# A change to a kernel

A Trainium2 kernel in raw Bass. Each change is traced through the code before it is run; then its result is given, and at the end why.

## The kernel

This version passes the check below. Parts that the changes do not touch are left out, as marked.

~~~python
from contextlib import ExitStack
import concourse.bass as bass
from concourse import mybir
P = 128
F32 = mybir.dt.float32
BF16 = mybir.dt.bfloat16
I32 = mybir.dt.int32
U16 = mybir.dt.uint16
NOWHERE = 65535
ALU = mybir.AluOpType
ACT = mybir.ActivationFunctionType
AX = mybir.AxisListType
CREDIT = 16
FAR = 1000000
BIG = 1e30
EPS = 1e-5
ACT_SET = "natural_log_exp_and_others"
def gnn_kernel(nc, x, src, dst, edge_attr, Ws0, Wn0, b0, Ws1, Wn1, b1, Wq, bq, Wk, bk, Wv, bv, We, be,
               Wskip, bskip, ln_g, ln_b, Wlin, blin, out):
    N, D = x.shape
    E = src.shape[0]
    HC = Wq.shape[1]
    H = HC // D
    SCALE = float(D) ** -0.5
    R = 4
    BLK = R * P
    NBLK = -(-N // BLK)
    NT = -(-E // P)
    TAIL = E - (NT - 1) * P
    TILES = 104
    assert TILES >= NT + 3 and TILES >= NBLK + 3 and D == P and H == 4
    SUP = TILES // R
    RED = -(-N // P)
    SLOTS = (SUP - 1) * BLK
    GT, LAG, XT, XD = 7, 10, 12, 20
    x1_tab = nc.dram_tensor("x1_tab", [N + SLOTS, D], F32).ap()
    h1e_tab = nc.dram_tensor("h1e_tab", [SLOTS, D], F32).ap()
    cut_m = nc.dram_tensor("cut_m", [NT * H, 4], F32).ap()
    unused = nc.dram_tensor("unused", [17 * BLK, D], F32).ap()
    redirect = nc.dram_tensor("redirect", [RED * P, 1], I32).ap()
    with ExitStack() as ctx:
        def sb(name, shape, dt=F32):
            return ctx.enter_context(nc.sbuf_tensor(name, shape, dt))
        def bank(name):
            return ctx.enter_context(nc.psum_tensor(name, [P, 512], F32))
        def sem(name):
            return ctx.enter_context(nc.semaphore(name))
        ident = sb("ident", [P, P])
        dst_row = sb("dst_row", [P, TILES * P], U16)
        Ws0_s, Wn0_s, Ws1_s, Wn1_s = (sb(n, [P, D]) for n in ("Ws0_s", "Wn0_s", "Ws1_s", "Wn1_s"))
        Wv_s, We_s, Wskip_s = (sb(n, [P, HC]) for n in ("Wv_s", "We_s", "Wskip_s"))
# ... lines 52 to 64 left out
        crow = sb("crow", [P, D])
# ... lines 66 to 68 left out
        SRC, DST, REP, EID = range(4)
# ... lines 70 to 80 left out
        ROWS = SLOTS // P
# ... lines 82 to 85 left out
        def carve(n):
            a = carve_at[0]
            carve_at[0] += n
            assert carve_at[0] <= 2 * ROWS * P
            return big[:, a:a + n]
# ... lines 91 to 127 left out
        b_nm3 = carve(4)
        b_small_end = carve_at[0]
        carve_at[0] = 0
        d_ea = [carve(D) for _ in range(4)]
        d_x1s = [carve(D) for _ in range(4)]
        d_x1d = [carve(D) for _ in range(XD)]
        d_xT = [carve(3 * D) for _ in range(XT)]
        d_same = [carve(P) for _ in range(2)]
        d_al, d_at = carve(H * NT), carve(H * NT)
        d_sel = carve(H * TILES)
        d_vex = carve(HC)
# ... lines 139 to 159 left out
        f_x1, f_x1c, f_z, f_z1, f_t, f_sum, f_out = (carve(D) for _ in range(7))
        def head_tail(t, at):
            return t.rearrange("p (h c) -> p h c", h=H)[:, :, at]
        d_end = carve_at[0]
        a_xs = [sb(f"a_xs{k}", [P, R, D]) for k in range(4)]
        a_same = [sb(f"a_same{k}", [P, R, P]) for k in range(2)]
        a_xsT, a_mnT, a_h1dT, a_xdT = (sb(n, [P, BLK]) for n in ("a_xsT", "a_mnT", "a_h1dT", "a_xdT"))
        a_rows = [sb(f"a_rows{k}", [P, R, D]) for k in range(2)]
        a_colT, a_colH = sb("a_colT", [P, P]), sb("a_colH", [P, P])
        a_colR = sb("a_colR", [P, 2 * P])
        a_st = sb("a_st", [P, 96])
        pb = [bank(f"pb{i}") for i in range(8)]
# ... lines 172 to 177 left out
        def step(name):
            if name not in steps:
                steps[name] = phase_scope[0].enter_context(nc.semaphore(name))
            return steps[name]
        def turn_end(it, ago=0):
            return it + (CREDIT + 1 - ago)
        def made(lags, name, it, lag):
            return turn_end(it, lag - lags[name])
        def freed(lags, name, it, lag, buffers):
            return turn_end(it, lag + buffers - lags[name])
        def landed(n):
            return n * 16 + 16
        def wait_apart(eng, s, value):
            eng.wait_ge(s, value)
            eng.sem_inc(s_passed, 1)
        def credit(eng, names):
            for n in names.split():
                eng.sem_inc(step(n), CREDIT)
# ... lines 196 to 203 left out
        dma_r = [sem(f"dma_r{k}") for k in range(2)]
        dma_c = [sem(f"dma_c{k}") for k in range(4)]
        dma_cr, dma_gc = ([sem(f"{n}{k}") for k in range(2)] for n in ("dma_cr", "dma_gc"))
        dma_ea, dma_xs, dma_xd, dma_co = ([sem(f"{n}{k}") for k in range(4)]
                                          for n in ("dma_ea", "dma_xs", "dma_xd", "dma_co"))
        dma_cs = [sem(f"dma_cs{k}") for k in range(8)]
        dma_f, dma_fx, dma_fo = sem("dma_f"), sem("dma_fx"), sem("dma_fo")
# ... lines 211 to 214 left out
        LOADS = []
# ... lines 216 to 219 left out
            def ld(o, i):
                LOADS.append(1)
                sp.dma_start(o, i).then_inc(s_ld, 16)
# ... lines 223 to 248 left out
        def gather_src(g, s):
            for r in range(min(R, NT - R * s)):
                g.indirect_dma_start(out=a_xs[s % 4][:, r, :], out_offset=None, in_=x,
                                     in_offset=bass.IndirectOffsetOnAxis(ap=idx[:, SRC, R * s + r:R * s + r + 1], axis=0),
                                     bounds_check=N - 1, oob_is_err=False).then_inc(dma_a[s % 4], 16)
# ... lines 254 to 284 left out
        NLOADS = 7 + 3 + 3 + 7 + 7 + 3 + 3
        vi = [0]
        pi = [0]
        def vdone(ins):
            vi[0] += 1
            ins.then_inc(s_sv, 1)
            return vi[0]
        def pdone(ins):
            pi[0] += 1
            ins.then_inc(s_sp, 1)
            return pi[0]
# ... lines 296 to 302 left out
            def w(n):
                pe.wait_ge(s_sv, vm[n])
# ... lines 305 to 332 left out
            def sum_heads(o, lhs, rhs):
                for h in range(H):
                    t = pe.matmul(o, lhs(h), rhs(h), start=(h == 0), stop=(h == H - 1))
                return t
# ... lines 337 to 354 left out
            def d(name, ins):
                ins.then_inc(s_sv, 1)
                count[0] += 1
                assert vm[name] == count[0], name
            def w(n):
                v.wait_ge(s_sv, vm[n])
            def p(n):
                v.wait_ge(s_sp, pm[n])
# ... lines 363 to 402 left out
            def less_mean(n, b, o, at, bias):
                p(n)
                v.tensor_reduce(col_s[:, at:at + 4], pb[b][:].rearrange("p (h d) -> p h d", h=H), AX.X, ALU.add)
                v.drain()
                v.scalar_tensor_tensor(out=col_s[:, at + 4:at + 8], in0=col_s[:, at:at + 4], scalar=1.0 / D,
                                       in1=vshare[:, bias:bias + 4], op0=ALU.mult, op1=ALU.subtract)
                v.drain()
                for h in range(H):
                    t = v.tensor_scalar(o[:, h, :], pb[b][:, h * P:(h + 1) * P], col_s[:, at + 4 + h:at + 5 + h], None,
                                        ALU.subtract)
                d(n, t)
# ... lines 414 to 488 left out
            d("crow", v.tensor_tensor(crow[:], pb[7][:, P:2 * P], set_b[:, D:2 * D], ALU.add))
# ... lines 490 to 497 left out
        PT, PH, PY, PMG = pb[0], pb[1], (pb[2], pb[3]), ((pb[4], pb[5]), (pb[6], pb[7]))
        last_base = N - BLK
        def base_of(j):
            return min(j * BLK, last_base)
        def rows_of(t, b):
            if isinstance(b, int):
                return t[b:b + BLK, :].rearrange("(p r) d -> p (r d)", r=R)
            return t[bass.ds(b, BLK), :].rearrange("(p r) d -> p (r d)", r=R)
        B_LAG = dict(b_pxT=0, b_xT=0, b_ph=0, b_h1=0, b_py=1, b_s1=1, b_bn1=1, b_x1=1, b_px1T=2, b_x1T=2, b_pmg=2,
                     b_x1c=2, b_vs=3, b_var=3, b_z=3, b_e=4, b_t=4, b_w=4, b_s2=5, b_bn2=5, b_nm3=5, b_o=6)
        AHEAD = 2
# ... lines 509 to 511 left out
            def ghost():
                ghosts[0] += 1
                return unused[(ghosts[0] - 1) * BLK:ghosts[0] * BLK, :].rearrange("(p r) d -> p (r d)", r=R)
            def turn(it, u, load, x1_at, out_at, before_x1=None, before_out=None):
                if load is not None:
                    sp.wait_ge(step("b_pxT"), freed(B_LAG, "b_pxT", it, -AHEAD, 4))
                    sp.dma_start(b_x[(u + AHEAD) % 4], load).then_inc(dma_ld[(u + AHEAD) % 4], 16)
                sp.wait_ge(step("b_o"), made(B_LAG, "b_o", it, out_lag))
                if before_out:
                    sp.wait_ge(before_out[0], landed(before_out[1]))
                sp.dma_start(out_at, b_o[u % 2]).then_inc(dma_st[u], 16)
                sp.wait_ge(step("b_x1"), made(B_LAG, "b_x1", it, x1_lag))
                if before_x1:
                    sp.wait_ge(before_x1[0], landed(before_x1[1]))
                sp.dma_start(x1_at, b_x1[(u - x1_lag) % 4]).then_inc(dma_st1[u], 16)
            def edge_turn(it):
                def place(t, j):
                    return rows_of(t, base_of(j)) if 0 <= j < NBLK else ghost()
                n = ((it - 1) % 4, (it - 1) // 4 + 1)
                turn(it, it % 4, rows_of(x, base_of(it + AHEAD)) if it + AHEAD < TILES else None,
                     place(x1_tab, it - x1_lag), place(out, it - out_lag),
                     (dma_st1[n[0]], n[1]) if it - x1_lag == NBLK - 1 else None,
                     (dma_st[n[0]], n[1]) if it - out_lag == NBLK - 1 else None)
# ... lines 535 to 582 left out
        def mv(t):
            return t.rearrange("p (r s) -> p r s", s=2)
# ... lines 585 to 676 left out
            def x1c(it, u):
                g.wait_ge(step("b_x1"), made(B_LAG, "b_x1", it, 2))
                g.wait_ge(step("b_z"), freed(B_LAG, "b_z", it, 2, 2))
                g.tensor_tensor(b_x1c[u % 2].rearrange("p (r d) -> p r d", r=R),
                                b_x1[(u - 2) % 4].rearrange("p (r d) -> p r d", r=R),
                                cl[:].rearrange("p (a d) -> p a d", a=1).to_broadcast([P, R, D]),
                                ALU.add).then_inc(step("b_x1c"), 1)
            def node_row(t):
                where = idx[:, DST, t:t + 1] if t < NT else tail_i[:, 0:1]
                g.indirect_dma_start(out=ypart[:, t, :], out_offset=None, in_=x,
                                     in_offset=bass.IndirectOffsetOnAxis(ap=where, axis=0),
                                     bounds_check=N - 1, oob_is_err=False).then_inc(dma_y[t % 4], 16)
            def redirect_rows(where, rows, k):
                g.indirect_dma_start(out=redirect, out_offset=bass.IndirectOffsetOnAxis(ap=where, axis=0), in_=rows,
                                     in_offset=None, bounds_check=N - 1, oob_is_err=False).then_inc(dma_p[k], 16)
# ... lines 692 to 728 left out
        NG = NT // R + 1
        LAST = NG - 1
        assert NT % R == 2 and NG * BLK <= SLOTS
        def after(eng, name, j):
            if not isinstance(j, int) or j >= 0:
                eng.wait_ge(step(name), j + 1)
        def after_apart(eng, name, j):
            if not isinstance(j, int) or j >= 0:
                wait_apart(eng, step(name), j + 1)
        def landed_before(eng, s, n):
            if not isinstance(n, int) or n > 0:
                eng.wait_ge(s, n * 16)
        def blocks(t):
            return t.rearrange("p (r d) -> p r d", r=R)
        def tile_of(t, r):
            return t[:, r * P:(r + 1) * P]
        def four_rows(row):
            return row.rearrange("p (a d) -> p a d", a=1).to_broadcast([P, R, D])
        def run_matrices(v, ph, s):
            after(v, ph + "_pmT", s - 2)
            for r in range(min(R, NT - R * s)):
                t = R * s + r
                m = v.tensor_scalar(a_same[s % 2][:, r, :], dst_row[:, t * P:(t + 1) * P], dst_f[:, t + 1:t + 2],
                                    rdeg[:, t:t + 1], ALU.is_equal, ALU.mult)
            m.then_inc(step(ph + "_mat"), 1)
        def edge_columns(v, ph, s, mT):
            n = min(R, NT - R * s)
            after(v, ph + "_mnT", s)
            v.tensor_copy(a_colT[:, R * s:R * s + n], blocks(mT)[:, 0:n, P - 1])
            v.tensor_copy(a_colH[:, R * s:R * s + n], blocks(mT)[:, 0:n, 0]).then_inc(step(ph + "_col"), 1)
        def split_means(pe, ph, o):
            after(pe, ph + "_col", LAST)
            pe.transpose(pb[1][:, 0:P], a_colT[:], ident[:])
            pe.transpose(pb[1][:, P:2 * P], a_colH[:], ident[:]).then_inc(step(ph + "_pcol"), 1)
            pe.wait_ge(step(ph + "_colR"), 1)
            pe.matmul(o, a_colR[:, 0:P], split_T[:, 1:P + 1], start=True, stop=False)
            pe.matmul(o, a_colR[:, P:2 * P], split_H[:, 1:P + 1], start=False, stop=True).then_inc(step(ph + "_pspl"), 1)
        def split_act(act, ph, o, mT):
            act.wait_ge(step(ph + "_pcol"), 1)
            act.activation(a_colR[:], pb[1][:, 0:2 * P], ACT.Copy).then_inc(step(ph + "_colR"), 1)
            act.wait_ge(step(ph + "_pspl"), 1)
            act.activation(tile_of(mT, NT % R), o, ACT.Copy).then_inc(step(ph + "_spl"), 1)
        def means(pe, s, o, rows):
            for r in range(min(R, NT - R * s)):
                t = pe.matmul(tile_of(o, r), rows(r), a_same[s % 2][:, r, :], start=True, stop=True)
            return t
        def a_pool(g):
            for s in range(4, NG):
                after(g, "a_pmT", s - 4)
                gather_src(g, s)
        def a_dve(v):
            run_matrices(v, "a", 0)
            for s in range(NG + 1):
# ... lines 782 to 785 left out
                if s >= 1:
                    yp = ypart[:, R * (s - 1):R * s, :]
                    after(v, "a_py", s - 1)
                    v.tensor_tensor(yp, blocks(pb[7][:]), yp, ALU.add).then_inc(step("a_yp"), 1)
                    after(v, "a_prow", s - 1)
                    landed_before(v, dma_r[(s - 1) % 2], (s - 1) // 2)
                    v.tensor_tensor(a_rows[(s - 1) % 2][:], blocks(pb[0][:]), four_rows(nb0[:]),
                                    ALU.add).then_inc(step("a_rows"), 1)
                if s < NG:
                    after(v, "a_ph1s", s)
                    v.tensor_tensor(h1s[:, R * s:R * s + R, :], blocks(pb[5][:]), four_rows(nb0[:]),
                                    ALU.max).then_inc(step("a_h1s"), 1)
        def a_act(act):
            for s in range(NG + 1):
# ... lines 800 to 803 left out
                if s < NG:
                    after(act, "a_pxs", s)
                    after(act, "a_ph1s", s - 1)
                    act.activation(a_xsT[:], pb[2][:], ACT.Copy).then_inc(step("a_xsT"), 1)
                    n = min(R, NT - R * s) * P
                    after(act, "a_pmT", s)
                    after(act, "a_ph1d", s - 1)
                    after(act, "a_col", s - 1)
                    act.activation(a_mnT[:, 0:n], pb[4][:, 0:n], ACT.Copy).then_inc(step("a_mnT"), 1)
                    after(act, "a_pxd", s)
                    act.activation(a_xdT[:], pb[3][:], ACT.Copy).then_inc(step("a_xdT"), 1)
                    if s == LAST:
                        split_act(act, "a", tile_of(pb[4], NT % R), a_mnT[:])
        def a_pe(pe):
            for k in range(4):
                pe.wait_ge(dma_y[k], 16 * len(range(k, NT + 1, 4)))
            for s in range(NG + 1):
                if s < NG:
                    pe.wait_ge(dma_a[s % 4], 16 * sum(min(R, NT - R * q) for q in range(s % 4, s + 1, 4)))
                    after(pe, "a_xsT", s - 1)
                    for r in range(R):
# ... lines 825 to 827 left out
                    after(pe, "a_mnT", s - 1)
                    means(pe, s, pb[4], lambda r: a_xs[s % 4][:, r, :]).then_inc(step("a_pmT"), 1)
                if s >= 1:
                    after(pe, "a_h1d", s - 1)
# ... lines 832 to 845 left out
                if s < NG:
# ... lines 847 to 857 left out
                    if s == LAST:
                        pe.wait_ge(step("a_spl"), 1)
                    pe.matmul(pb[6][:], Wn0_s[:], a_mnT[:], start=False, stop=True).then_inc(step("a_ph1d"), 1)
        def store_rows(sp, name, queues, tab, base):
            for s in range(NG):
                after(sp, name, s)
                sp.dma_start(tab[base + s * BLK:base + (s + 1) * BLK, :].rearrange("(r p) d -> p r d", p=P),
                             a_rows[s % 2][:]).then_inc(queues[s % 2], 16)
            for k in range(2):
                sp.wait_ge(queues[k], 16 * len(range(k, NG, 2)))
        def a_sync(sp):
            store_rows(sp, "a_rows", dma_r, h1e_tab, 0)
        def c_pool(g):
            for s in range(NG):
                landed_before(g, dma_c[s % 4], R * (s // 4))
                after(g, "c_pmT", s - 2)
                for r in range(min(R, NT - R * s)):
                    t = R * s + r
                    g.indirect_dma_start(out=h1s[:, t, :], out_offset=None, in_=h1e_tab,
                                         in_offset=bass.IndirectOffsetOnAxis(ap=hidx[:, t:t + 1], axis=0),
                                         bounds_check=SLOTS - 1, oob_is_err=False).then_inc(dma_c[s % 4], 16)
        c_mnT = (a_mnT, a_xsT)
        c_stat = (a_st[:, 0:24], a_st[:, 64:88])
        MT, YB = (pb[2], pb[3]), (pb[4], pb[5])
        def four(j):
            return ypart[:, R * j:R * j + R, :]
        def c_pe(pe):
            for s in range(NG + 1):
                if s < NG:
                    pe.wait_ge(dma_c[s % 4], 16 * sum(min(R, NT - R * q) for q in range(s % 4, s + 1, 4)))
                    after(pe, "c_mat", s)
                    after(pe, "c_mnT", s - 2)
                    means(pe, s, MT[s % 2], lambda r: h1s[:, R * s + r, :]).then_inc(step("c_pmT"), 1)
                    if s == LAST:
                        split_means(pe, "c", tile_of(MT[s % 2], NT % R))
                if s >= 1:
                    j = s - 1
                    after(pe, "c_y", j - 2)
                    after(pe, "c_mnT", j)
                    if j == LAST:
                        pe.wait_ge(step("c_spl"), 1)
                    for r in range(R):
                        t = pe.matmul(tile_of(YB[j % 2], r), tile_of(c_mnT[j % 2], r), Wn1_s[:], start=True, stop=True)
                    t.then_inc(step("c_py"), 1)
        def c_act(act):
            for s in range(NG + 2):
                if s < NG:
                    n = min(R, NT - R * s) * P
                    after(act, "c_pmT", s)
                    after(act, "c_py", s - 2)
                    after(act, "c_col", s - 2)
                    act.activation(c_mnT[s % 2][:, 0:n], MT[s % 2][:, 0:n], ACT.Copy).then_inc(step("c_mnT"), 1)
                if s == LAST:
                    split_act(act, "c", tile_of(MT[s % 2], NT % R), c_mnT[s % 2][:])
                if s >= 2:
                    j = s - 2
                    after(act, "c_bn", j)
                    act.activation(a_st[:, 32:36], mv(a_st[:, 24:32])[:, :, 1], ACT.Ln, bias=eps[:, 0:1]).then_inc(step("c_l"), 1)
                    after(act, "c_l", j)
                    after(act, "c_n0", j - 1)
                    act.activation(a_st[:, 36:40], a_st[:, 32:36], ACT.Exp, scale=-0.5).then_inc(step("c_r"), 1)
                    after(act, "c_nm", j)
                    landed_before(act, dma_cr[j % 2], j // 2)
                    for r in range(R):
                        t = act.activation(a_rows[j % 2][:, r, :], ypart[:, R * j + r, :], ACT.Identity,
                                           scale=a_st[:, 36 + r:37 + r], bias=a_st[:, 40 + r:41 + r])
                    t.then_inc(step("c_x1"), 1)
        def c_dve(v):
            run_matrices(v, "c", 0)
            for s in range(NG + 2):
                if s < NG:
                    if s + 1 < NG:
                        run_matrices(v, "c", s + 1)
                    v.tensor_tensor(four(s), four(s), four_rows(crow[:]), ALU.add).then_inc(step("c_yc"), 1)
                    edge_columns(v, "c", s, c_mnT[s % 2][:])
                if s >= 2:
                    j = s - 2
                    after(v, "c_r", j)
                    v.scalar_tensor_tensor(out=a_st[:, 44:48], in0=mv(a_st[:, 24:32])[:, :, 0], scalar=-1.0,
                                           in1=a_st[:, 36:40], op0=ALU.mult, op1=ALU.mult).then_inc(step("c_n0"), 1)
                    after(v, "c_n0", j)
                    after(v, "c_x1", j - 1)
                    v.tensor_scalar(a_st[:, 40:44], a_st[:, 44:48], 1.0, None, ALU.add).then_inc(step("c_nm"), 1)
                if 1 <= s <= NG:
                    j = s - 1
                    after(v, "c_py", j)
                    after(v, "c_yc", j)
                    v.tensor_tensor(four(j), blocks(YB[j % 2][:]), four(j), ALU.add).then_inc(step("c_y"), 1)
                    after(v, "c_y", j)
                    for r in range(R):
                        t = v.bn_stats(c_stat[j % 2][:, 6 * r:6 * r + 6], ypart[:, R * j + r, :])
                    t.then_inc(step("c_st"), 1)
                    after_apart(v, "c_st", j)
                    after_apart(v, "c_l", j - 1)
                    for r in range(R):
                        t = v.bn_aggr(a_st[:, 24 + 2 * r:26 + 2 * r], c_stat[j % 2][:, 6 * r:6 * r + 6])
                    t.then_inc(step("c_bn"), 1)
        def c_sync(sp):
            store_rows(sp, "c_x1", dma_cr, x1_tab, N)
        TB, OTB, PB, GB, VB, OB0, OB1, LB = pb
        OB = (OB0, OB1)
        LY = LB[:, 0:D]
        MEAN, VAR, RS = 0, 1, 2
        def hs(t, h):
            return t[:, h * D:(h + 1) * D]
        D_TURNS = NT + LAG + 3
        GROUPS = -(-NT // GT)
        def live(j):
            return 0 <= j < NT
        def ends_group(j):
            return live(j) and (j % GT == GT - 1 or j == NT - 1)
        def rows_in(g):
            return H * min(GT, NT - GT * g)
        def saves(k, c, step_, skip):
            return len([j for j in range(k, c + 1, step_) if j != skip]) if c >= k else 0
        def saved(eng, queues, n, c):
            if c >= 0:
                k = c % n
                eng.wait_ge(queues[k], 16 * (saves(k, c, n, NT - 1) + saves(k, c, n, 0)))
        def d_sync(sp):
            def load(j):
                n = TAIL if j == NT - 1 else P
                after(sp, "d_pT", j - 4)
                sp.dma_start(d_ea[j % 4][0:n, :], edge_attr[j * P:j * P + n, :]).then_inc(dma_ea[j % 4], 16)
            def save(c):
                after(sp, "d_on", c)
                if c < NT - 1:
                    sp.dma_start(f_T[c:c + 1, :], d_on[c % 4][P - 1:P, :]).then_inc(dma_co[c % 4], 16)
                    sp.dma_start(f_s[c:c + 1, 0:4], scr[c % 8][P - 1:P, :]).then_inc(dma_cs[c % 8], 16)
                if c > 0:
                    sp.dma_start(f_H[c - 1:c, :], d_on[c % 4][0:1, :]).then_inc(dma_co[c % 4], 16)
                    sp.dma_start(f_s[c - 1:c, 4:8], scr[c % 8][0:1, :]).then_inc(dma_cs[c % 8], 16)
            for j in range(3):
                load(j)
            sp.dma_start(f_x1, x1_tab[N + NT * P:N + NT * P + P, :]).then_inc(dma_fx, 16)
            for it in range(D_TURNS):
                c = it - LAG - 1
                if live(it + 3):
                    load(it + 3)
                if c == 0:
                    sp.wait_ge(step("f_init"), 1)
                if live(c):
                    save(c)
                if ends_group(it - 4):
                    g = (it - 4) // GT
                    n = rows_in(g)
                    after(sp, "g_cut", g)
                    sp.dma_start(cut_m[H * GT * g:H * GT * g + n, :], g_cut[g % 2][0:n, :]).then_inc(dma_gc[g % 2], 16)
                if it == NT + 4:
                    for k in range(2):
                        sp.wait_ge(dma_gc[k], 16 * len(range(k, GROUPS, 2)))
                    sp.wait_ge(step("f_init"), 1)
                    both = cut_m.rearrange("(t h) c -> t (h c)", h=H)
                    sp.dma_start(f_mt[0:NT - 1, :], both[0:NT - 1, :]).then_inc(dma_f, 16)
                    sp.dma_start(f_mh[0:NT - 1, :], both[1:NT, :]).then_inc(dma_f, 16)
        def d_pool(g):
            def gather(j):
                after(g, "d_pT", j - 4)
                after(g, "d_al", j - XD)
                after(g, "d_x1c", j - XD)
                after(g, "d_w", j - XD)
                for a, o, q in ((0, d_x1s[j % 4], dma_xs[j % 4]), (1, d_x1d[j % XD], dma_xd[j % 4])):
                    g.indirect_dma_start(out=o, out_offset=None, in_=x1_tab,
                                         in_offset=bass.IndirectOffsetOnAxis(ap=look[:, a, j:j + 1], axis=0),
                                         bounds_check=N + SLOTS - 1, oob_is_err=False).then_inc(q, 16)
            for j in range(2):
                gather(j)
            for it in range(D_TURNS):
                if live(it + 2):
                    gather(it + 2)
                if live(it - LAG):
                    j = it - LAG
                    g.wait_ge(dma_xd[j % 4], 16 * (j // 4 + 1))
                    after(g, "d_z", j - 4)
                    g.tensor_tensor(d_x1c[j % 4], d_x1d[j % XD], cl[:], ALU.add).then_inc(step("d_x1c"), 1)
                if live(it - LAG - 3):
                    j = it - LAG - 3
                    after(g, "d_o2", j)
                    g.indirect_dma_start(out=out, out_offset=bass.IndirectOffsetOnAxis(ap=idx[:, REP, j:j + 1], axis=0),
                                         in_=d_out[j % 4], in_offset=None, bounds_check=N - 1,
                                         oob_is_err=False).then_inc(dma_o[j % 4], 16)
                if it == NT:
                    g.wait_ge(dma_fx, 16)
                    g.tensor_tensor(f_x1c, f_x1, cl[:], ALU.add).then_inc(step("f_x1c"), 1)
            g.wait_ge(step("f_out"), 1)
            g.indirect_dma_start(out=out, out_offset=bass.IndirectOffsetOnAxis(ap=split_i[:], axis=0),
                                 in_=f_out, in_offset=None, bounds_check=N - 1, oob_is_err=False).then_inc(dma_fo, 16)
            for u in range(4):
                g.wait_ge(dma_o[u], 16 * len(range(u, NT, 4)))
            g.wait_ge(dma_fo, 16)
        FOL = ((VB, 0), (VB, 1), (VB, 2), (OB0, 0), (OB0, 1), (OB0, 2), (OB1, 0), (OB1, 1), (OB1, 2), (OTB, 0), (OTB, 1),
               (OTB, 2), (LB, 0), (LB, 1))
        def d_pe(pe):
            def X(b, a):
                return d_xT[b % XT][:, a * D:(a + 1) * D]
# ... lines 1053 to 1060 left out
            for it in range(D_TURNS):
                a, b, c = it, it - LAG, it - LAG - 1
                if ends_group(a - 4):
                    g = (a - 4) // GT
                    n = rows_in(g)
                    after(pe, "g_row", g)
                    pe.transpose(GB[:, 2 * P:2 * P + n], g_at[0:n, :], ident[0:n, 0:n]).then_inc(step("g_pat"), 1)
                if live(a):
                    pe.wait_ge(dma_ea[a % 4], 16 * (a // 4 + 1))
                    pe.wait_ge(dma_xs[a % 4], 16 * (a // 4 + 1))
                    pe.wait_ge(dma_xd[a % 4], 16 * (a // 4 + 1))
                    after(pe, "d_xT", a - 1)
                    for i, s_ in enumerate((d_x1s[a % 4], d_x1d[a % XD], d_ea[a % 4])):
                        t = pe.transpose(TB[:, i * P:(i + 1) * P], s_, ident[:])
                    t.then_inc(step("d_pT"), 1)
                if live(b):
                    if b == 0:
                        pe.wait_ge(step("g_fol"), 5)
                    after(pe, "d_vex", b - 1)
                    pe.matmul(VB[:], X(b, 0), Wv_s[:], start=True, stop=False)
                    pe.matmul(VB[:], X(b, 2), We_s[:], start=False, stop=True).then_inc(step("d_pV"), 1)
                    after(pe, "d_on", b - 2)
                    pe.matmul(OB[b % 2][:], X(b, 1), Wskip_s[:], start=True, stop=False)
                if ends_group(a - 1):
# ... lines 1085 to 1087 left out
                    after(pe, "g_at", g - 1)
                    pe.transpose(GB[0:n, 0:P], d_al[:, H * GT * g:H * GT * g + n], ident[:]).then_inc(step("g_pal"), 1)
                if live(c):
                    after(pe, "d_on", c)
# ... lines 1092 to 1095 left out
                if live(a):
                    after(pe, "d_xT", a)
                    after(pe, "d_al", a - 1)
                    pe.matmul(PB[:], X(a, 0), Aqk_s[:], start=True, stop=False)
                    pe.matmul(PB[:], X(a, 2), Aqe_s[:], start=False, stop=True).then_inc(step("d_pP"), 1)
                if live(b):
                    after(pe, "d_same", b)
                    after(pe, "d_vex", b)
                    pe.matmul(OB[b % 2][:], d_same[b % 2], d_vex, start=False, stop=True).then_inc(step("d_pN"), 1)
                if live(c):
                    after(pe, "d_onT", c)
# ... lines 1107 to 1116 left out
                if it == NT + 8:
                    pe.wait_ge(step("f_w"), 1)
                    pe.matmul(GB[:, 0:H], f_same, f_w[:, 0:H], start=True, stop=False)
                    pe.matmul(GB[:, 0:H], f_same, f_w[:, H:2 * H], start=False, stop=True).then_inc(step("f_pL"), 1)
            pe.wait_ge(step("f_vT"), 1)
            pe.matmul(VB[:], f_same, f_vT, start=True, stop=False)
            pe.wait_ge(step("f_vH"), 1)
            pe.matmul(VB[:], f_same, f_vH, start=False, stop=True).then_inc(step("f_pN"), 1)
            pe.wait_ge(step("f_on"), 1)
            for h in range(H):
# ... lines 1127 to 1133 left out
        def d_act(act):
            for it in range(D_TURNS):
                a, b, c, d = it, it - LAG, it - LAG - 1, it - LAG - 2
                if live(a):
                    after(act, "d_pT", a)
                    after(act, "d_pN", a - XT)
                    act.activation(d_xT[a % XT], TB[:, 0:3 * P], ACT.Copy).then_inc(step("d_xT"), 1)
                if live(c):
                    after(act, "d_nm", c)
                    after(act, "d_pO", c - 4)
# ... lines 1144 to 1150 left out
                if ends_group(a - 4):
                    g = (a - 4) // GT
                    n = rows_in(g)
                    after(act, "g_pat", g)
                    act.activation(d_at[:, H * GT * g:H * GT * g + n], GB[:, 2 * P:2 * P + n], ACT.Copy).then_inc(step("g_at"), 1)
                if live(b):
                    after(act, "g_at", b // GT)
                    after(act, "d_pV", b)
                    after(act, "d_pN", b - 1)
                    for h in range(H):
                        t = act.activation(hs(d_vex, h), hs(VB, h), ACT.Copy, scale=d_at[:, H * b + h:H * b + h + 1])
                    t.then_inc(step("d_vex"), 1)
                if live(d):
                    after(act, "d_bn2", d)
                    act.activation(d_lw2, d_mv2[:, 1:2], ACT.Ln, bias=eps[:, 0:1]).then_inc(step("d_ln2"), 1)
                    after(act, "d_ln2", d)
                    act.activation(d_rs2, d_lw2, ACT.Exp, scale=-0.5).then_inc(step("d_rs2"), 1)
                if live(c):
                    after(act, "d_pO", c)
                    after(act, "d_pY", c - 1)
                    act.activation(d_onT, OTB[:], ACT.Copy).then_inc(step("d_onT"), 1)
                if ends_group(a - 1):
                    g = (a - 1) // GT
# ... lines 1174 to 1184 left out
                if live(b):
                    after(act, "d_bn", b)
                    act.activation(d_lw, scr[b % 8][:, VAR:VAR + 1], ACT.Ln, bias=eps[:, 0:1]).then_inc(step("d_ln"), 1)
                    after(act, "d_ln", b)
                    act.activation(scr[b % 8][:, RS:RS + 1], d_lw, ACT.Exp, scale=-0.5).then_inc(step("d_rs"), 1)
            act.wait_ge(step("f_sw"), 1)
            for h in range(H):
# ... lines 1192 to 1195 left out
            act.wait_ge(step("f_ln"), 1)
            act.activation(f_rs, f_lw, ACT.Exp, scale=-0.5).then_inc(step("f_rs"), 1)
            act.wait_ge(step("f_nm"), 1)
            act.activation(f_on, VB[:], ACT.Identity, scale=f_rs, bias=f_nm).then_inc(step("f_on"), 1)
            act.wait_ge(step("f_pO"), 1)
            act.activation(f_onT, OTB[:], ACT.Copy).then_inc(step("f_onT"), 1)
# ... lines 1202 to 1209 left out
        def d_dve(v):
# ... lines 1211 to 1228 left out
            def follow(t, g, n, fwd):
                row = t[0:n, g * (P + 1):(g + 1) * (P + 1)]
                return row[:, 0:P] if fwd else row[:, 1:P + 1][:, ::-1]
            def maxima(g, n):
                after(v, "g_pal", g)
                after(v, "g_row", g - 1)
                v.tensor_tensor_scan(g_f[0:n, :], follow(g_msk, g, n, True), GB[0:n, 0:P], 0.0, ALU.add,
                                     ALU.max).then_inc(step("g_f"), 1)
                after(v, "g_f", g)
                v.tensor_tensor_scan(g_m[0:n, ::-1], follow(g_msk, g, n, False), g_f[0:n, ::-1], 0.0, ALU.add,
                                     ALU.max).then_inc(step("g_m"), 1)
                after(v, "g_m", g)
                after(v, "g_ex", g - 1)
                v.tensor_tensor(g_d[0:n, :], GB[0:n, 0:P], g_m[0:n, :], ALU.subtract).then_inc(step("g_sub"), 1)
            def sums(g, n):
                after(v, "g_ex", g)
                v.tensor_tensor_scan(g_f[0:n, :], follow(g_fol, g, n, True), g_ex[0:n, :], 0.0, ALU.mult,
                                     ALU.add).then_inc(step("g_s"), 1)
                after(v, "g_s", g)
                v.tensor_tensor_scan(g_den[0:n, ::-1], follow(g_fol, g, n, False), g_f[0:n, ::-1], 0.0, ALU.mult,
                                     ALU.max).then_inc(step("g_den"), 1)
            def shares(g, n):
                after(v, "g_den", g)
                v.reciprocal(g_r[0:n, :], g_den[0:n, :]).then_inc(step("g_r"), 1)
                landed_before(v, dma_gc[g % 2], g // 2)
                v.tensor_copy(g_cut[g % 2][0:n, 0:2], g_m[0:n, 0:P:P - 1])
                v.tensor_copy(g_cut[g % 2][0:n, 2:4], g_den[0:n, 0:P:P - 1]).then_inc(step("g_cut"), 1)
                after(v, "g_r", g)
                after(v, "g_pat", g - 1)
                v.tensor_tensor(g_at[0:n, :], g_ex[0:n, :], g_r[0:n, :], ALU.mult).then_inc(step("g_row"), 1)
            for it in range(D_TURNS):
# ... lines 1260 to 1272 left out
                    after(v, "d_pN", b - 2)
                    v.tensor_scalar(d_same[b % 2], dst_row[:, b * P:(b + 1) * P], dst_f[:, b + 1:b + 2], None,
                                    ALU.is_equal).then_inc(step("d_same"), 1)
                if live(d):
                    after(v, "d_e", d)
                    v.scalar_tensor_tensor(out=d_t, in0=d_e, scalar=1.0, in1=d_z[d % 2], op0=ALU.min,
                                           op1=ALU.max).then_inc(step("d_t"), 1)
                    after(v, "d_t", d)
                    after(v, "d_o2", d - 2)
                    v.tensor_tensor(d_w[d % 2], d_t, d_x1d[d % XD], ALU.add).then_inc(step("d_w"), 1)
                    after(v, "d_w", d)
                    v.bn_stats(d_st2, d_w[d % 2]).then_inc(step("d_s2"), 1)
# ... lines 1285 to 1393 left out
_INS = ['x', 'src', 'dst', 'edge_attr_128', 'L0_gnn_W_self0', 'L0_gnn_W_neigh0', 'L0_gnn_b0', 'L0_gnn_W_self1',
# ... lines 1395 to 1397 left out
_OUTS = [((50000, 128), 'float32')]
def kernel(**inputs):
# ... lines 1400 to 1405 left out
    for name in _INS:
        a = _np.ascontiguousarray(inputs[name])
        arrays[f"in_{name}_dram"] = a
        args.append(nc.dram_tensor(f"in_{name}_dram", a.shape, _mybir.dt.from_np(a.dtype), kind="ExternalInput").ap())
    for i, (shape, dtype) in enumerate(_OUTS):
        dt = _mybir.dt.from_np(_np.dtype(dtype))
        args.append(nc.dram_tensor(f"out_{i}_dram", shape, dt, kind="ExternalOutput").ap())
# ... lines 1413 to 1416 left out
~~~

## The check

Each version is built for the chip and then run in the instruction-level simulator with its race detector on. The run must end, and the outputs must be finite and agree with the reference within bounds. A version can fail by a data race, a semaphore race, a deadlock, NaN or inf, wrong values, a read of memory that it has not written, or a refusal by the build. The simulator fills memory that was never written with NaN and refuses most reads of bytes that still belong to an earlier tile.

## Change 1, to the kernel above

~~~diff
--- before.py
+++ after.py
@@ -35,6 +35,8 @@
     GT, LAG, XT, XD = 7, 10, 12, 20
     x1_tab = nc.dram_tensor("x1_tab", [N + SLOTS, D], F32).ap()
     h1e_tab = nc.dram_tensor("h1e_tab", [SLOTS, D], F32).ap()
+    ve_tab = nc.dram_tensor("ve_tab", [NT * P, HC], F32).ap()
+    eT_tab = nc.dram_tensor("eT_tab", [NT * P, D], F32).ap()
     cut_m = nc.dram_tensor("cut_m", [NT * H, 4], F32).ap()
     unused = nc.dram_tensor("unused", [17 * BLK, D], F32).ap()
     redirect = nc.dram_tensor("redirect", [RED * P, 1], I32).ap()
@@ -128,7 +130,6 @@
         b_nm3 = carve(4)
         b_small_end = carve_at[0]
         carve_at[0] = 0
-        d_ea = [carve(D) for _ in range(4)]
         d_x1s = [carve(D) for _ in range(4)]
         d_x1d = [carve(D) for _ in range(XD)]
         d_xT = [carve(3 * D) for _ in range(XT)]
@@ -165,6 +166,9 @@
         a_same = [sb(f"a_same{k}", [P, R, P]) for k in range(2)]
         a_xsT, a_mnT, a_h1dT, a_xdT = (sb(n, [P, BLK]) for n in ("a_xsT", "a_mnT", "a_h1dT", "a_xdT"))
         a_rows = [sb(f"a_rows{k}", [P, R, D]) for k in range(2)]
+        c_ve = [sb(f"c_ve{k}", [P, HC]) for k in range(4)]
+        d_ve = [t[:] for t in c_ve]
+        d_vs = [t[:].rearrange("p r d -> p (r d)") for t in a_same]
         a_colT, a_colH = sb("a_colT", [P, P]), sb("a_colH", [P, P])
         a_colR = sb("a_colR", [P, 2 * P])
         a_st = sb("a_st", [P, 96])
@@ -204,6 +208,14 @@
         dma_r = [sem(f"dma_r{k}") for k in range(2)]
         dma_c = [sem(f"dma_c{k}") for k in range(4)]
         dma_cr, dma_gc = ([sem(f"{n}{k}") for k in range(2)] for n in ("dma_cr", "dma_gc"))
+        def dma_ce(k):
+            return step(f"dma_ce{k}")
+        def dma_et(k):
+            return step(f"dma_et{k}")
+        def dma_vs(k):
+            return step(f"dma_vs{k}")
+        def dma_ve(k):
+            return step(f"dma_ve{k}")
         dma_ea, dma_xs, dma_xd, dma_co = ([sem(f"{n}{k}") for k in range(4)]
                                           for n in ("dma_ea", "dma_xs", "dma_xd", "dma_co"))
         dma_cs = [sem(f"dma_cs{k}") for k in range(8)]
@@ -787,6 +799,8 @@
                     yp = ypart[:, R * (s - 1):R * s, :]
                     after(v, "a_py", s - 1)
                     v.tensor_tensor(yp, blocks(pb[7][:]), yp, ALU.add).then_inc(step("a_yp"), 1)
+                    after(v, "a_yp", s - 1)
+                    v.tensor_tensor(yp, yp, four_rows(crow[:]), ALU.add).then_inc(step("a_yc"), 1)
                     after(v, "a_prow", s - 1)
                     landed_before(v, dma_r[(s - 1) % 2], (s - 1) // 2)
                     v.tensor_tensor(a_rows[(s - 1) % 2][:], blocks(pb[0][:]), four_rows(nb0[:]),
@@ -878,7 +892,15 @@
                                          bounds_check=SLOTS - 1, oob_is_err=False).then_inc(dma_c[s % 4], 16)
         c_mnT = (a_mnT, a_xsT)
         c_stat = (a_st[:, 0:24], a_st[:, 64:88])
-        MT, YB = (pb[2], pb[3]), (pb[4], pb[5])
+        MT, YB, TE, VE = (pb[2], pb[3]), (pb[4], pb[5]), pb[0], (pb[6], pb[7])
+        c_ea, c_eT = a_xs[0:2], a_xs[2:4]
+        def tiles_of(s):
+            return range(min(R, NT - R * s))
+        def attr_out(eng, copy, s, r):
+            t = R * s + r
+            after(eng, f"c_pve{r % 2}", t // 2)
+            landed_before(eng, dma_vs(t % 4), t // 4)
+            copy(c_ve[t % 4][:], VE[r % 2][:]).then_inc(step(f"c_ve{r % 2}"), 1)
         def four(j):
             return ypart[:, R * j:R * j + R, :]
         def c_pe(pe):
@@ -890,6 +912,11 @@
                     means(pe, s, MT[s % 2], lambda r: h1s[:, R * s + r, :]).then_inc(step("c_pmT"), 1)
                     if s == LAST:
                         split_means(pe, "c", tile_of(MT[s % 2], NT % R))
+                    pe.wait_ge(dma_ce(s % 2), 16 * loads_of(s))
+                    after(pe, "c_eT", s - 1)
+                    for r in tiles_of(s):
+                        t = pe.transpose(tile_of(TE, r), c_ea[s % 2][:, r, :], ident[:])
+                    t.then_inc(step("c_pea"), 1)
                 if s >= 1:
                     j = s - 1
                     after(pe, "c_y", j - 2)
@@ -899,6 +926,11 @@
                     for r in range(R):
                         t = pe.matmul(tile_of(YB[j % 2], r), tile_of(c_mnT[j % 2], r), Wn1_s[:], start=True, stop=True)
                     t.then_inc(step("c_py"), 1)
+                if s < NG:
+                    after(pe, "c_eT", s)
+                    for r in tiles_of(s):
+                        after(pe, f"c_ve{r % 2}", (R * s + r) // 2 - 1)
+                        pe.matmul(VE[r % 2][:], c_eT[s % 2][:, r, :], We_s[:], start=True, stop=True).then_inc(step(f"c_pve{r % 2}"), 1)
         def c_act(act):
             for s in range(NG + 2):
                 if s < NG:
@@ -907,8 +939,13 @@
                     after(act, "c_py", s - 2)
                     after(act, "c_col", s - 2)
                     act.activation(c_mnT[s % 2][:, 0:n], MT[s % 2][:, 0:n], ACT.Copy).then_inc(step("c_mnT"), 1)
-                if s == LAST:
-                    split_act(act, "c", tile_of(MT[s % 2], NT % R), c_mnT[s % 2][:])
+                    if s == LAST:
+                        split_act(act, "c", tile_of(MT[s % 2], NT % R), c_mnT[s % 2][:])
+                    after(act, "c_pea", s)
+                    after(act, "c_pve1", (R * s) // 2 - 1)
+                    landed_before(act, dma_et(s % 2), s // 2)
+                    act.activation(c_eT[s % 2][:].rearrange("p r d -> p (r d)")[:, 0:n], TE[:, 0:n],
+                                   ACT.Copy).then_inc(step("c_eT"), 1)
                 if s >= 2:
                     j = s - 2
                     after(act, "c_bn", j)
@@ -922,13 +959,15 @@
                         t = act.activation(a_rows[j % 2][:, r, :], ypart[:, R * j + r, :], ACT.Identity,
                                            scale=a_st[:, 36 + r:37 + r], bias=a_st[:, 40 + r:41 + r])
                     t.then_inc(step("c_x1"), 1)
+                if s < NG:
+                    for r in tiles_of(s)[0::2]:
+                        attr_out(act, lambda o, i: act.activation(o, i, ACT.Copy), s, r)
         def c_dve(v):
             run_matrices(v, "c", 0)
             for s in range(NG + 2):
                 if s < NG:
                     if s + 1 < NG:
                         run_matrices(v, "c", s + 1)
-                    v.tensor_tensor(four(s), four(s), four_rows(crow[:]), ALU.add).then_inc(step("c_yc"), 1)
                     edge_columns(v, "c", s, c_mnT[s % 2][:])
                 if s >= 2:
                     j = s - 2
@@ -941,19 +980,60 @@
                 if 1 <= s <= NG:
                     j = s - 1
                     after(v, "c_py", j)
-                    after(v, "c_yc", j)
                     v.tensor_tensor(four(j), blocks(YB[j % 2][:]), four(j), ALU.add).then_inc(step("c_y"), 1)
                     after(v, "c_y", j)
                     for r in range(R):
                         t = v.bn_stats(c_stat[j % 2][:, 6 * r:6 * r + 6], ypart[:, R * j + r, :])
                     t.then_inc(step("c_st"), 1)
+                if s < NG:
+                    attr_out(v, v.tensor_copy, s, 1)
+                if 1 <= s <= NG:
+                    j = s - 1
                     after_apart(v, "c_st", j)
                     after_apart(v, "c_l", j - 1)
                     for r in range(R):
                         t = v.bn_aggr(a_st[:, 24 + 2 * r:26 + 2 * r], c_stat[j % 2][:, 6 * r:6 * r + 6])
                     t.then_inc(step("c_bn"), 1)
+                if s < NG and 3 in tiles_of(s):
+                    attr_out(v, v.tensor_copy, s, 3)
+        def loads_of(s):
+            return sum(1 if (q + 1) * BLK <= E else NT - R * q for q in range(s % 2, s + 1, 2))
         def c_sync(sp):
-            store_rows(sp, "c_x1", dma_cr, x1_tab, N)
+            def load(s):
+                after(sp, "c_pea", s - 2)
+                if (s + 1) * BLK <= E:
+                    sp.dma_start(c_ea[s % 2][:], edge_attr[s * BLK:(s + 1) * BLK, :].rearrange("(r p) d -> p r d", p=P)
+                                 ).then_inc(dma_ce(s % 2), 16)
+                else:
+                    for r in tiles_of(s):
+                        at = s * BLK + r * P
+                        n = min(P, E - at)
+                        sp.dma_start(c_ea[s % 2][0:n, r, :], edge_attr[at:at + n, :]).then_inc(dma_ce(s % 2), 16)
+            for s in range(2):
+                load(s)
+            for s in range(NG + 2):
+                if s < NG:
+                    n = len(tiles_of(s))
+                    after(sp, "c_eT", s)
+                    sp.dma_start(eT_tab[s * BLK:s * BLK + n * P, :].rearrange("(r p) d -> p r d", p=P),
+                                 c_eT[s % 2][:, 0:n, :]).then_inc(dma_et(s % 2), 16)
+                    if s + 2 < NG:
+                        load(s + 2)
+                if s >= 2:
+                    j = s - 2
+                    after(sp, "c_x1", j)
+                    sp.dma_start(x1_tab[N + j * BLK:N + (j + 1) * BLK, :].rearrange("(r p) d -> p r d", p=P),
+                                 a_rows[j % 2][:]).then_inc(dma_cr[j % 2], 16)
+                if s < NG:
+                    for r in tiles_of(s):
+                        i = R * s + r
+                        after(sp, f"c_ve{r % 2}", i // 2)
+                        sp.dma_start(ve_tab[i * P:(i + 1) * P, :], c_ve[i % 4][:]).then_inc(dma_vs(i % 4), 16)
+            for k in range(2):
+                sp.wait_ge(dma_cr[k], 16 * len(range(k, NG, 2)))
+                sp.wait_ge(dma_et(k), 16 * len(range(k, NG, 2)))
+            for k in range(4):
+                sp.wait_ge(dma_vs(k), 16 * len(range(k, NT, 4)))
         TB, OTB, PB, GB, VB, OB0, OB1, LB = pb
         OB = (OB0, OB1)
         LY = LB[:, 0:D]
@@ -976,9 +1056,11 @@
                 eng.wait_ge(queues[k], 16 * (saves(k, c, n, NT - 1) + saves(k, c, n, 0)))
         def d_sync(sp):
             def load(j):
-                n = TAIL if j == NT - 1 else P
-                after(sp, "d_pT", j - 4)
-                sp.dma_start(d_ea[j % 4][0:n, :], edge_attr[j * P:j * P + n, :]).then_inc(dma_ea[j % 4], 16)
+                after(sp, "d_pP", j - 4)
+                sp.dma_start(d_xT[j % XT][:, 2 * D:3 * D], eT_tab[j * P:(j + 1) * P, :]).then_inc(dma_ea[j % 4], 16)
+            def load_values(j):
+                after(sp, "d_vs", j - 4)
+                sp.dma_start(d_ve[j % 4], ve_tab[j * P:(j + 1) * P, :]).then_inc(dma_ve(j % 4), 16)
             def save(c):
                 after(sp, "d_on", c)
                 if c < NT - 1:
@@ -994,6 +1076,8 @@
                 c = it - LAG - 1
                 if live(it + 3):
                     load(it + 3)
+                if live(it - LAG + 3):
+                    load_values(it - LAG + 3)
                 if c == 0:
                     sp.wait_ge(step("f_init"), 1)
                 if live(c):
@@ -1066,19 +1150,17 @@
                     after(pe, "g_row", g)
                     pe.transpose(GB[:, 2 * P:2 * P + n], g_at[0:n, :], ident[0:n, 0:n]).then_inc(step("g_pat"), 1)
                 if live(a):
-                    pe.wait_ge(dma_ea[a % 4], 16 * (a // 4 + 1))
                     pe.wait_ge(dma_xs[a % 4], 16 * (a // 4 + 1))
                     pe.wait_ge(dma_xd[a % 4], 16 * (a // 4 + 1))
                     after(pe, "d_xT", a - 1)
-                    for i, s_ in enumerate((d_x1s[a % 4], d_x1d[a % XD], d_ea[a % 4])):
+                    for i, s_ in enumerate((d_x1s[a % 4], d_x1d[a % XD])):
                         t = pe.transpose(TB[:, i * P:(i + 1) * P], s_, ident[:])
                     t.then_inc(step("d_pT"), 1)
                 if live(b):
                     if b == 0:
                         pe.wait_ge(step("g_fol"), 5)
-                    after(pe, "d_vex", b - 1)
-                    pe.matmul(VB[:], X(b, 0), Wv_s[:], start=True, stop=False)
-                    pe.matmul(VB[:], X(b, 2), We_s[:], start=False, stop=True).then_inc(step("d_pV"), 1)
+                    after(pe, "d_vs", b - 1)
+                    pe.matmul(VB[:], X(b, 0), Wv_s[:], start=True, stop=True).then_inc(step("d_pV"), 1)
                     after(pe, "d_on", b - 2)
                     pe.matmul(OB[b % 2][:], X(b, 1), Wskip_s[:], start=True, stop=False)
                 if ends_group(a - 1):
@@ -1097,6 +1179,7 @@
                     after(pe, "d_xT", a)
                     after(pe, "d_al", a - 1)
                     pe.matmul(PB[:], X(a, 0), Aqk_s[:], start=True, stop=False)
+                    pe.wait_ge(dma_ea[a % 4], 16 * (a // 4 + 1))
                     pe.matmul(PB[:], X(a, 2), Aqe_s[:], start=False, stop=True).then_inc(step("d_pP"), 1)
                 if live(b):
                     after(pe, "d_same", b)
@@ -1137,7 +1220,7 @@
                 if live(a):
                     after(act, "d_pT", a)
                     after(act, "d_pN", a - XT)
-                    act.activation(d_xT[a % XT], TB[:, 0:3 * P], ACT.Copy).then_inc(step("d_xT"), 1)
+                    act.activation(d_xT[a % XT][:, 0:2 * P], TB[:, 0:2 * P], ACT.Copy).then_inc(step("d_xT"), 1)
                 if live(c):
                     after(act, "d_nm", c)
                     after(act, "d_pO", c - 4)
@@ -1155,10 +1238,10 @@
                     act.activation(d_at[:, H * GT * g:H * GT * g + n], GB[:, 2 * P:2 * P + n], ACT.Copy).then_inc(step("g_at"), 1)
                 if live(b):
                     after(act, "g_at", b // GT)
-                    after(act, "d_pV", b)
+                    after(act, "d_vs", b)
                     after(act, "d_pN", b - 1)
                     for h in range(H):
-                        t = act.activation(hs(d_vex, h), hs(VB, h), ACT.Copy, scale=d_at[:, H * b + h:H * b + h + 1])
+                        t = act.activation(hs(d_vex, h), hs(d_vs[b % 2], h), ACT.Copy, scale=d_at[:, H * b + h:H * b + h + 1])
                     t.then_inc(step("d_vex"), 1)
                 if live(d):
                     after(act, "d_bn2", d)
@@ -1273,6 +1356,10 @@
                     after(v, "d_pN", b - 2)
                     v.tensor_scalar(d_same[b % 2], dst_row[:, b * P:(b + 1) * P], dst_f[:, b + 1:b + 2], None,
                                     ALU.is_equal).then_inc(step("d_same"), 1)
+                    after(v, "d_pV", b)
+                    v.wait_ge(dma_ve(b % 4), 16 * (b // 4 + 1))
+                    after(v, "d_vex", b - 2)
+                    v.tensor_tensor(d_vs[b % 2], VB[:], d_ve[b % 4], ALU.add).then_inc(step("d_vs"), 1)
                 if live(d):
                     after(v, "d_e", d)
                     v.scalar_tensor_tensor(out=d_t, in0=d_e, scalar=1.0, in1=d_z[d % 2], op0=ALU.min,
~~~

### Trace

**Step 1. Hunks in order.**
- New DRAM tables `ve_tab` [NT·P, HC] and `eT_tab` [NT·P, D].
- The `d_ea` carve is removed, and later carves in `big` move down 512 columns.
- New SBUF `c_ve[0..3]` [128, 512], aliased as `d_ve`; `d_vs` aliases `a_same`.
- `dma_ce/et/vs/ve` are made through `step()`.
- `a_dve`: the `crow` add moves here (`a_yp` wait, `a_yc` increment).
- `TE=pb[0]`, `VE=pb[6],pb[7]`, `c_ea=a_xs[0:2]`, `c_eT=a_xs[2:4]`, `attr_out`.
- `c_pe`: transposes into TE and matmuls into VE.
- `c_act`: TE to `c_eT`, and even-r `attr_out`.
- `c_dve`: the `c_yc` add and wait are removed; odd-r `attr_out` is added.
- `c_sync`: attribute loads and stores to three tables.
- `d_sync`: loads `eT_tab` into `d_xT[..][:, 2D:3D]` and `ve_tab` into `d_ve`.
- `d_pe`, `d_act`, `d_dve`: two transposes, a single VB matmul, a `d_vs` stage.

**Step 2. Sizes.** The asserts give `NT % 4 == 2` and NT ≤ 101, but E is not printed. NT=98 is the largest value allowed and serves as the example: NG=25, LAST=24. The last group holds tiles 96 and 97. `TAIL` is at most 128.

**Step 3. `c_pve`/`c_ve` counts.** Tile t has the parity of r, and it is number t//2 on its semaphore.
- PE waits for `c_ve{r%2}` ≥ t//2 before it overwrites VE, which covers the copy of tile t−2. For t=0 and 1 the index is −1 and the wait is skipped.
- `attr_out` waits for `c_pve` ≥ t//2+1 and for `dma_vs(t%4)` ≥ 16·(t//4). For t=4 that is 16, the store of tile 0.
- ACT reads only pb[6] and DVE only pb[7], so the banks differ.
- Final counts: `dma_vs` uses `range(k,98,4)` = 25, 25, 24, 24, which matches the stores.

**Step 4. TE and `c_eT`.**
- The PE transposes of group s wait for `c_eT` ≥ s, so the previous evacuation of pb[0] is done.
- ACT waits for `c_pea` ≥ s+1, for `c_pve1` ≥ 2s and for `dma_et` ≥ 16·(s//2). The `c_pve1` wait covers every odd matmul up to group s−1. Matmuls complete in order, as the Trainium skill, "TensorE: Matmul & The Clock Gate", states, so the readers of `c_eT[s%2]` from group s−2 are finished.
- `split_means` uses pb[1] and MT, not pb[0].

**Step 5. `dma_ce`.** `loads_of(0)=1` and `loads_of(2)=2`. For s=24 there are 12 full loads plus 2 if E < 12800, giving 14, which matches the two tail DMAs. Could two load groups be in flight on one semaphore? `load(s+2)` waits for `c_pea` ≥ s+1, and that follows PE's wait on the full count, so they cannot. In the tail tile, rows n..127 of `c_ea[0][:,1,:]` keep group 22's attributes, which are written and finite.

**Step 6. Cycle search in phase c, trip s.**
- PE runs means(s), transposes(s), YB(s−1), waits for `c_eT` s, then runs VE r0..r3. r2 needs ACT's r0 copy and r3 needs DVE's r1 copy.
- ACT reaches its r0 copy only after the j=s−2 block. That block needs `c_bn(j)`, made in DVE trip s−1, and `c_nm(j)`, made in DVE trip s after `edge_columns` and `c_r`. Both come before DVE's `attr_out(s,1)`.
- DVE's `c_py(s−1)` is issued by PE ahead of the VE matmuls.
- DVE's r3 copy follows `bn_aggr`, which needs `c_l(s−2)`, issued by ACT before its `attr_out`.
- ACT's `dma_vs` wait needs SP trip s−1. That trip needs `c_eT(s−1)`, `c_x1(s−3)` and `c_ve` of group s−1, all from earlier trips.
- At LAST, ACT runs mnT then the split, and PE's `split_means` needs `c_col(LAST)` from DVE after `c_mnT`. The orders agree, and no cycle closes.

**Step 7. The moved `crow` add.** `a_yc` is incremented, but no printed line waits on it.
- The next access to `four(j)` is the `c_dve` add, in a later phase. The lines that close a phase are left out. The printed code restarts step counts per phase and reuses banks, with no explicit waits for those banks between phases.
- Within phase a, the read-after-write on `yp` is closed by `after(v, "a_yp", s - 1)`.
- `crow` is written in `setup_dve` by `d("crow", ...)`. Its order against phase a lies in the omitted lines.
- Groups 0..NG−1 each get the add once, as before. Whether phase a reads `ypart` group s−1 again after `a_yp` is in the omitted `a_pe` lines. `a_pe` reads it for the transposes, which precede `a_py`.

**Step 8. `eT_tab` layout.** `c_eT[:, r, :]` is [feature, edge]. The store writes partition p to row t·P+p, and the load returns the same [128,128] block. `X(a,2)` is therefore still the transposed tile. `ve_tab` rows are edges, which matches VB's partitions. The sum V = x·Wv + ea·We is unchanged apart from fp32 rounding order.

**Step 9. The DMA into `d_xT[j%12][:, 2D:3D]`.** This is the suspect access, since ACT's write to the same slot waits for `d_pN(a−12)` while the DMA waits only for `d_pP(j−4)`.
- `X(b,2)` no longer feeds VB. Its only printed reader is the PB matmul `X(a,2)`, which increments `d_pP`.
- The previous occupant is tile j−12 < j−4, so it has been read.
- ACT now writes only columns `0:2P`, which are disjoint.
- `dma_ea[j%4]`: `d_pP(j−4)` follows PE's wait for 16·((j−4)//4+1), so only one DMA is in flight per semaphore. For j=3 the wait is skipped, and for j=4 it needs `d_pP` ≥ 1.
- With the carve shift, the tail no longer reads `d_ea` at all.

**Step 10. `d_ve` and `d_vs`.**
- `load_values` starts at it=7 with j=0 and ends at j=97, it=104 < D_TURNS=111. It waits for `d_vs` ≥ j−3, the add that read the slot. That add is in DVE turn j+6 = it−1.
- DVE waits for `d_pV(b)`, for `dma_ve` ≥ 16·(b//4+1) and for `d_vex(b−2)`, which frees `d_vs[b%2]`.
- The add has one PSUM input and one SBUF input, which is legal.
- PE's next VB write waits for `d_vs(b−1)`.
- The final `f_same` matmul into VB follows the OB matmul that waited for `d_vex(97)`, which itself followed `d_vs(97)`.
- The `FOL` setup use of VB stays gated by `g_fol` ≥ 5 ahead of `d_pV(0)`.

**Step 11. Cycle search in phase d.** DVE now blocks in turn `it` on `d_pV(b)`.
- PE issues `d_pV(b)` after `g_pat`, which needs `g_row`, after the transposes of a, and after `d_vs(b−1)`.
- The call of `shares` sits in omitted `d_dve` lines. If `g_row` were emitted after the b block in the same turn, a cycle would form. The printed timing puts `g_pal` at a−1 and `g_pat` at a−4, three turns apart, which leaves room for maxima, sums and shares in earlier turns.
- ACT waits for `d_vs(b)` after `d_nm(c)`, whose place in `d_dve` is left out.
- SP's `load(it+3)` needs `d_pP(it−1)`, and PE needs only a load from three turns earlier.

**Step 12. Space and semaphores.** SBUF grows by 4×2 KiB = 8 KiB per partition, and the total cannot be formed because the allocations are left out. Phase c gains 8 DMA semaphores and 6 step semaphores and loses `c_yc`. Phase d gains 5. The `then_inc` on DMAs is 16 throughout.

**Step 13. Weighing.** No printed line gives a certain fault. The riskiest new access is the DMA into the third column block of `d_xT`, closed by `after(sp, "d_pP", j - 4)`. The residual risks, in order, are the 8 KiB or semaphore budget at build, an order cycle around `d_vs` through omitted `d_dve` lines, and the unwaited `a_yc`. The forecast is a pass.

Verdict before the run: it passes the check (chance of passing: 62 in 100).

### Result

The version passed the check.

## Why change 1 passed

A near version deadlocked:

~~~text
DeadlockException: Deadlock detected!
simulate(): machine quiescent with 14 timeline(s) still parked — deadlock:
  Core 0: PE waits for ACT, ACT waits for PE.
  The program has branches, so an instruction said to be still to come may never run.
  Core 0: PE is stuck at I-5925 (Matmult, kernel.py:776): c_colR (Sem245) is 0 and must be >= 1. ACT I-6526 (Activation, kernel.py:780) would add 1, but comes 2 instructions after I-6523, where ACT is stuck.
  Core 0: ACT is stuck at I-6523 (EventSemaphore, just before kernel.py:945): c_pea (Sem227) is 24 and must be >= 25. PE I-5930 (Matmult, kernel.py:918) would add 1, but comes 4 instructions after I-5925, where PE is stuck.
[cut]
~~~

From that version to this one:

~~~diff
--- before.py
+++ after.py
@@ -940,4 +940,6 @@
                     after(act, "c_col", s - 2)
                     act.activation(c_mnT[s % 2][:, 0:n], MT[s % 2][:, 0:n], ACT.Copy).then_inc(step("c_mnT"), 1)
+                    if s == LAST:
+                        split_act(act, "c", tile_of(MT[s % 2], NT % R), c_mnT[s % 2][:])
                     after(act, "c_pea", s)
                     after(act, "c_pve1", (R * s) // 2 - 1)
@@ -945,6 +947,4 @@
                     act.activation(c_eT[s % 2][:].rearrange("p r d -> p (r d)")[:, 0:n], TE[:, 0:n],
                                    ACT.Copy).then_inc(step("c_eT"), 1)
-                if s == LAST:
-                    split_act(act, "c", tile_of(MT[s % 2], NT % R), c_mnT[s % 2][:])
                 if s >= 2:
                     j = s - 2
@@ -1057,5 +1057,5 @@
         def d_sync(sp):
             def load(j):
-                after(sp, "d_pP", j - XT)
+                after(sp, "d_pP", j - 4)
                 sp.dma_start(d_xT[j % XT][:, 2 * D:3 * D], eT_tab[j * P:(j + 1) * P, :]).then_inc(dma_ea[j % 4], 16)
             def load_values(j):
~~~

The weak place is the trip `s == LAST` of phase c. There `c_pe` calls `split_means` before the new attribute transposes. PE stops at `pe.wait_ge(step(ph + "_colR"), 1)` and increments `c_pea` only afterwards.

The rule comes from the code and the message: each engine works through its stream in order, so a wait may not stand ahead of the increment that the other engine needs first.

The change indents `split_act` into the `if s < NG` block and so keeps it directly after the `c_mnT` copy, ahead of `after(act, "c_pea", s)`. ACT then waits for `c_pcol`, raises `c_colR`, waits for `c_pspl`, raises `c_spl`, and only then waits for `c_pea`. This is the order of PE's stream.

The near version left `split_act` behind the `c_eT` copy. ACT stood at I-6523 with `c_pea` at 24, needing 25 = LAST+1. PE stood at I-5925 with `c_colR` at 0, needing 1. The increment that each engine needed, I-6526 for PE and I-5930 for ACT, lay behind the other engine's wait. The diff's third hunk, `j - XT` to `j - 4` in `d_sync`, lies in phase d and has no part in this cycle; the message says nothing about it.

The original kernel also had `split_act` after the `if s < NG` block, which then ended with the `c_mnT` copy. It was safe because no `c_pea` wait stood before it. The pass is a simulator result; a chip is not run.

The trace in hindsight. The forecast was right. Step 6 decided it: "At LAST, ACT runs mnT then the split" checks the order that the near version broke. Step 13 ranked the `d_xT` DMA as riskiest instead.

Step 2 guessed NT=98; the message's wait for 25 gives NG=25 and, with `NT % R == 2`, confirms 98. Steps 7, 11 and 12 rested on left-out lines; step 7's remark on what `a_pe` reads was a guess. The pass settles, at build, the space and semaphore budget and, in the simulator, the cycle around `d_vs` and the unwaited `a_yc`.

To carry over. When a raw Bass change adds a cross-engine wait inside a loop that has a special exchange in one trip, such as `split_means` and `split_act`, write out both engines' streams for that trip. Check that each increment stands ahead of any wait that depends on the other engine getting past it.
